# A change to a kernel

A Trainium2 kernel in Tile. Each change is traced through the code before it is run; then its result is given, and at the end why.

## The inputs

From the reference program:

~~~python
kernel_name = 'mk_conv_seq_d2_conv_nhwc128_c3e75e'
~~~

The reference program's inputs, by name, type and shape:

~~~text
x: float32 [8, 128, 128, 128]
L0_conv_w_qkv: float32 [128, 384]
L0_conv_w_out: float32 [128, 128]
L0_conv_b_out: float32 [128]
L0_conv_gamma: float32 [128]
L0_conv_beta: float32 [128]
L1_conv_Win: float32 [128, 512]
L1_conv_conv_w: float32 [256, 1, 3, 3]
L1_conv_conv_b: float32 [256]
L1_conv_Wxproj: float32 [256, 10]
L1_conv_dt_weight: float32 [4, 256, 8]
L1_conv_A_log: float32 [1024, 1]
L1_conv_D_param: float32 [1024]
L1_conv_dt_bias: float32 [1024]
L1_conv_gamma: float32 [256]
L1_conv_beta: float32 [256]
L1_conv_Wout: float32 [256, 128]
~~~

## The kernel

This version passes the check below. Parts that the changes do not touch are left out, as marked.

~~~python
from contextlib import ExitStack, contextmanager
import concourse.bass as bass
import concourse.tile as tile
from concourse import mybir
from concourse.masks import make_identity
from concourse._compat import with_exitstack
F32 = mybir.dt.float32
BF16 = mybir.dt.bfloat16
AF = mybir.ActivationFunctionType
ALU = mybir.AluOpType
AX = mybir.AxisListType
PSUM = bass.MemoryType.PSUM
DRAM = bass.MemoryType.DRAM
P = 128
B = 8
H = W = 128
L = H * W
NH, HD = 4, 32
NC2 = 2
R = 8
K = 4
GW = 4
GN = GW * H
NG = W // GW
CH = 1024
CW = CH // H
NCH = L // CH
EPS0 = 1e-3
EPS1 = 1e-5
NAT, TURN = 0, 1
def split3(nc, parts, x):
    for j in range(3):
        nc.vector.tensor_copy(parts[j], x)
        if j < 2:
            nc.vector.tensor_tensor(x, x, parts[j], ALU.subtract)
def pipeline(n, stages):
    for t in range(n + max(lag for lag, _ in stages)):
        for lag, stage in stages:
            if 0 <= t - lag < n:
                stage(t - lag)
def deepest_first(*stages):
    return [(i, s) for i, s in reversed(list(enumerate(stages)))]
@contextmanager
def in_order(tc):
    bb = tc.nc.cur_bb
    first = len(bb.bb.instructions)
    yield
    assert tc.nc.cur_bb is bb
    info = mybir.DependencyInfo(mybir.DependencyClass.NoSync, mybir.DependencyReason.DATA)
    last = {}
    for i in bb.bb.instructions[first:]:
        if i.engine in last:
            tc.add_manual_dep(i, last[i.engine].name, info, reason="in_order")
        last[i.engine] = i
@with_exitstack
def layer0(ctx: ExitStack, tc, xT, w_qkv, w_out, b_out, gamma, beta, win, x1, zs):
    nc = tc.nc
    const = ctx.enter_context(tc.tile_pool(name="l0c", bufs=1))
    xp = ctx.enter_context(tc.tile_pool(name="l0x", bufs=2))
    wp = ctx.enter_context(tc.tile_pool(name="l0w", bufs=3))
    sm = ctx.enter_context(tc.tile_pool(name="l0s", bufs=4))
    ps = ctx.enter_context(tc.tile_pool(name="l0p", bufs=7, space=PSUM))
    psc = ctx.enter_context(tc.tile_pool(name="l0pc", bufs=1, space=PSUM))
    ident = const.tile([P, P], F32, name="ident")
    make_identity(nc, ident)
    ones = const.tile([P, P], F32, name="ones")
    nc.vector.memset(ones, 1.0)
    half = const.tile([P, GW], F32, name="half")
    nc.vector.memset(half, -0.5)
    wq = const.tile([P, 3 * P], F32, name="wq")
    nc.sync.dma_start(wq, w_qkv)
    wz = const.tile([P, NC2 * P], F32, name="wz")
    nc.sync.dma_start(wz, win[:, NC2 * P :])
    wo = const.tile([P, P], F32, name="wo")
    nc.sync.dma_start(wo, w_out)
    bb = const.tile([P, GW, P], F32, name="bb")
    for i in range(GW):
        nc.sync.dma_start(bb[:, i, :], b_out.to_broadcast([P, P]))
    gb = const.tile([P, 2], F32, name="gb")
    nc.sync.dma_start(gb[:, 0:1], gamma)
    nc.sync.dma_start(gb[:, 1:2], beta)
    mean = const.tile([P, 2], F32, name="mean")
# ... lines 83 to 88 left out
    for i in range(3):
        vt = const.tile([P, GW, P + 1], F32, name=f"vt{i}")
        nc.vector.memset(vt[:, :, P : P + 1], 1.0)
        vts.append(vt)
    for i in range(2):
        cn = const.tile([P, P], F32, name=f"ctxn{i}")
        nc.vector.memset(cn, 0.0)
        ctxs.append(cn)
    def load(b):
        x = xp.tile([P, W, H], F32, name="x")
        for i in range(8):
            s = slice(16 * i, 16 * i + 16)
            nc.sync.dma_start(x[:, s, :], xT[b, :, s, :])
        return x
    def gate(b, x, g):
        v = x.rearrange("p w h -> p h w") if b % K >= 2 else x
        z = wp.tile([P, NC2, GW, P], F32, name="z", bufs=2)
        for c in range(NC2):
            pz = ps.tile([P, GW, P], F32, name="pz", tag="ps")
            nc.tensor.matmul(
                pz, wz[:, c * P : c * P + P], v[:, g * GW : (g + 1) * GW, :], start=True, stop=True
            )
            nc.scalar.activation(z[:, c], pz, AF.Silu)
        dst = zs[b].rearrange("c p l -> p c l")[:, :, g * GN : g * GN + GN]
        nc.sync.dma_start(dst, z.rearrange("p c w h -> p c (w h)"))
    def row_max(x, gate_of):
        mx = sm.tile([P, NG], F32, name="mx", bufs=2)
        for g in range(NG):
            pk = ps.tile([P, GW, P], F32, name="pk", tag="ps")
            for i in range(GW):
                nc.tensor.matmul(pk[:, i, :], x[:, g * GW + i, :], wq[:, P : 2 * P], start=True, stop=True)
            nc.vector.tensor_reduce(mx[:, g : g + 1], pk, AX.XY, ALU.max)
            if gate_of:
                gate(*gate_of, g)
        m = sm.tile([P, 1], F32, name="m")
        nc.vector.tensor_reduce(m, mx, AX.X, ALU.max)
        dg = sm.tile([P, P], F32, name="dg", bufs=2)
        nc.vector.tensor_scalar(dg, ident, m, None, ALU.mult)
        pm = ps.tile([P, P], F32, name="pm", tag="ps")
        nc.tensor.matmul(pm, ones, dg, start=True, stop=True)
        mb = sm.tile([P, 1, P], F32, name="mb", bufs=2)
        nc.scalar.copy(mb[:, 0, :], pm)
        return mb
    def context(b, x, mb):
        pc = psc.tile([P, P + 1], F32, name="pc")
        eks = {}
        def project(g):
            xg = x[:, g * GW : (g + 1) * GW, :]
            pk = ps.tile([P, GW, P], F32, name="pkT", tag="ps")
            nc.tensor.matmul(pk, wq[:, P : 2 * P], xg, start=True, stop=True)
            pv = ps.tile([P, GW, P], F32, name="pvT", tag="ps")
            nc.tensor.matmul(pv, wq[:, 2 * P : 3 * P], xg, start=True, stop=True)
            eks[g] = ek = wp.tile([P, GW, P], F32, name="ek")
            nc.vector.tensor_tensor(ek, pk, mb.to_broadcast([P, GW, P]), ALU.subtract)
            nc.scalar.copy(vts[g % 3][:, :, 0:P], pv)
            nc.scalar.activation(ek, ek, AF.Exp)
        def add(g):
            ek = eks.pop(g)
            for i in range(GW):
                nc.tensor.matmul(
                    pc, ek[:, i, :], vts[g % 3][:, i, :],
                    start=(g == 0 and i == 0), stop=(g == NG - 1 and i == GW - 1),
                )
        pipeline(NG, deepest_first(project, add))
        rs = sm.tile([P, 1], F32, name="rs")
        nc.vector.reciprocal(rs, pc[:, P : P + 1])
        cn = ctxs[b % 2]
        for h in range(NH):
            s = slice(HD * h, HD * h + HD)
            nc.vector.tensor_scalar(cn[s, s], pc[s, s], rs[s, :], HD**-0.5, ALU.mult, ALU.mult)
        return cn
    def attend(b, x, cn):
        qs, gs, os, vs = {}, {}, {}, {}
        def query(g):
            pq = ps.tile([P, GW * NH, HD], F32, name="pq", tag="ps")
            nc.tensor.matmul(pq, wq[:, 0:P], x[:, g * GW : (g + 1) * GW, :], start=True, stop=True)
            qm = sm.tile([P, GW * NH, 1], F32, name="qm")
            nc.vector.tensor_reduce(qm, pq, AX.X, ALU.max)
            qs[g] = q = wp.tile([P, GW * NH, HD], F32, name="q", bufs=4)
            nc.vector.tensor_tensor(q, pq, qm.to_broadcast([P, GW * NH, HD]), ALU.subtract)
            nc.scalar.activation(q, q, AF.Exp)
        def normalize(g):
            q = qs[g]
            t = sm.tile([P, GW * NH, 1], F32, name="qs")
            nc.vector.tensor_reduce(t, q, AX.X, ALU.add)
            nc.vector.reciprocal(t, t)
            nc.gpsimd.tensor_tensor(q, q, t.to_broadcast([P, GW * NH, HD]), ALU.mult)
        def through_wo(g):
            q = qs.pop(g).rearrange("p (w n) d -> p w (n d)", w=GW)
            pg = ps.tile([P, GW, P], F32, name="pg", tag="ps")
            for i in range(GW):
                nc.tensor.matmul(pg[:, i, :], q[:, i, :], wo, start=True, stop=True)
            gs[g] = gt = wp.tile([P, GW, P], F32, name="gt")
            nc.scalar.copy(gt, pg)
        def through_context(g):
            po = ps.tile([P, GW, P], F32, name="po", tag="ps")
            nc.tensor.matmul(po, cn, gs.pop(g), start=True, stop=True)
            os[g] = o = wp.tile([P, GW, P], F32, name="o", bufs=5)
            nc.vector.tensor_tensor(o, po, bb, ALU.add)
            vs[g] = sq = wp.tile([P, GW, P], F32, name="sq")
            nc.scalar.activation(sq, o, AF.Square)
        def variance(g):
            var = sm.tile([P, GW], F32, name="var")
            nc.vector.tensor_reduce(var, vs[g], AX.X, ALU.add)
            nc.gpsimd.tensor_scalar(var, var, 1.0 / P, EPS0, ALU.mult, ALU.add)
            vs[g] = rstd = sm.tile([P, GW, 1], F32, name="rstd")
            nc.gpsimd.tensor_tensor(rstd[:, :, 0], var, half, ALU.pow)
        def scale(g):
            o = os[g]
            nc.vector.tensor_tensor(o, o, vs.pop(g).to_broadcast([P, GW, P]), ALU.mult)
        def finish(g):
            o = os.pop(g)
            pt = ps.tile([P, GW, P], F32, name="pt", tag="ps")
            for i in range(GW):
                nc.tensor.transpose(pt[:, i, :], o[:, i, :], ident)
            y = wp.tile([P, GW, P], F32, name="x1t")
            nc.scalar.activation(y, pt, AF.Identity, bias=gb[:, 1:2], scale=gb[:, 0:1])
            xg = x[:, g * GW : (g + 1) * GW, :]
            nc.gpsimd.tensor_tensor(xg, y, xg, ALU.add)
            if g % 2 == 1:
                t = x[:, (g - 1) * GW : (g + 1) * GW, :].rearrange("p w h -> p (w h)")
                nc.sync.dma_start(x1[b][:, (g - 1) * GN : (g + 1) * GN], t)
        pipeline(
            NG,
            deepest_first(query, normalize, through_wo, through_context, variance, scale, finish),
        )
    x, before = load(0), None
    for b in range(B):
        mb = row_max(x, before)
        nxt = load(b + 1) if b + 1 < B else None
        cn = context(b, x, mb)
        attend(b, x, cn)
        x, before = nxt, (b, x)
    for g in range(NG):
        gate(*before, g)
@with_exitstack
def layer1_front(ctx: ExitStack, tc, x1, win, conv_w, conv_b, wxp, d_par, ubs, xds, xps, gs):
    nc = tc.nc
    const = ctx.enter_context(tc.tile_pool(name="l1c", bufs=1))
    big = ctx.enter_context(tc.tile_pool(name="l1b", bufs=1))
    io = ctx.enter_context(tc.tile_pool(name="l1i", bufs=2))
    wp = ctx.enter_context(tc.tile_pool(name="l1w", bufs=6))
    ps = ctx.enter_context(tc.tile_pool(name="l1p", bufs=4, space=PSUM))
    ident = const.tile([P, P], F32, name="ident1")
    make_identity(nc, ident)
    bsel = const.tile([P, P], F32, name="bsel")
    nc.vector.tensor_copy(bsel, ident[:, R : R + 1].to_broadcast([P, P]))
    one3 = const.tile([3, P], BF16, name="one3")
    nc.vector.memset(one3, 1.0)
    wi = const.tile([P, 4 * P], F32, name="wi")
    nc.sync.dma_start(wi, win)
    cw = const.tile([P, NC2, 9], F32, name="cw")
    nc.sync.dma_start(cw, conv_w.rearrange("(c p) t -> p c t", p=P))
    cb = const.tile([P, NC2], F32, name="cb")
    nc.sync.dma_start(cb, conv_b.rearrange("(c p) o -> p (c o)", p=P))
    wx = const.tile([P, NC2, R + 2], F32, name="wx")
    nc.sync.dma_start(wx, wxp.rearrange("(c p) r -> p c r", p=P))
    sd = const.tile([P, K, NC2], F32, name="sd")
    nc.sync.dma_start(sd, d_par.rearrange("(k c p) o -> p k (c o)", p=P, c=NC2))
    xbs, xdt = [], []
    for i in range(2):
        xb = const.tile([P, NC2, CW + 2, H + 2], F32, name=f"xb{i}")
        nc.gpsimd.memset(xb, 0.0)
        xbs.append(xb)
        xd = const.tile([P, CH], F32, name=f"xd{i}")
        nc.gpsimd.memset(xd, 0.0)
        xdt.append(xd)
    ures = big.tile([P, NC2, L], F32, name="ures")
    uturn = ures.rearrange("p c (w h) -> p c h w", h=H)
    def natural(b):
        x1s, xd, accs = {}, {}, {}
        def load(g):
            x1s[g] = t = io.tile([P, CH], F32, name="x1t", bufs=1)
            nc.sync.dma_start(t, x1[b][:, g * CH : g * CH + CH])
        def project(g):
            x = x1s.pop(g)
            xb = xbs[g % 2]
            for c in range(NC2):
                px = ps.tile([P, CW, H], F32, name="pxb", tag="ps")
                for hf in range(2):
                    nc.tensor.matmul(
                        px[:, hf * 4 : hf * 4 + 4, :], wi[:, c * P : c * P + P],
                        x[:, hf * 512 : hf * 512 + 512], start=True, stop=True,
                    )
                nc.scalar.copy(xb[:, c, 1 : CW + 1, 1 : H + 1], px)
            inner = slice(1, H + 1)
            if g == 0:
                nc.gpsimd.memset(xb[:, :, 0, :], 0.0)
            else:
                old = xbs[(g - 1) % 2]
                nc.scalar.copy(old[:, :, CW + 1, inner], xb[:, :, 1, inner])
                nc.scalar.copy(xb[:, :, 0, inner], old[:, :, CW, inner])
            if g == NCH - 1:
                nc.gpsimd.memset(xb[:, :, CW + 1, :], 0.0)
        def at(g, c, dw, dh):
            return xbs[g % 2][:, c, 1 + dw : 1 + dw + CW, 1 + dh : 1 + dh + H]
        def conv_back(g):
            accs[g] = []
            for c in range(NC2):
                acc = wp.tile([P, CW, H], F32, name="acc", tag="w")
                nc.scalar.activation(acc, at(g, c, 0, 0), AF.Copy, scale=cw[:, c, 4:5])
                for dh in (-1, 0, 1):
                    t = 3 * (dh + 1)
                    tap = io.tile([P, CW, H], F32, name="tap", bufs=3)
                    nc.scalar.activation(tap, at(g, c, -1, dh), AF.Copy, scale=cw[:, c, t : t + 1])
                    nc.gpsimd.tensor_tensor(acc, acc, tap, ALU.add)
                accs[g].append(acc)
        def conv_next(g):
            for c, acc in enumerate(accs[g]):
                for dw, dh in ((0, -1), (0, 1), (1, -1), (1, 0), (1, 1)):
                    t = 3 * (dh + 1) + dw + 1
                    nc.vector.scalar_tensor_tensor(
                        acc, at(g, c, dw, dh), cw[:, c, t : t + 1], acc, ALU.mult, ALU.add
                    )
        def finish(g):
            for c, acc in enumerate(accs.pop(g)):
                u = ures[:, c, g * CH : g * CH + CH]
                nc.scalar.activation(u, acc.rearrange("p w h -> p (w h)"), AF.Silu, bias=cb[:, c : c + 1])
        def by_rows(g):
            px = ps.tile([P, CH], F32, name="px", tag="ps")
            for hf in range(2):
                s = slice(hf * 512, hf * 512 + 512)
                for c in range(NC2):
                    u = ures[:, c, g * CH + hf * 512 : g * CH + hf * 512 + 512]
                    nc.tensor.matmul(px[0 : R + 2, s], wx[:, c, :], u, start=(c == 0), stop=(c == NC2 - 1))
            xd[g] = t = xdt[g % 2]
            nc.scalar.copy(t[0 : R + 2, :], px[0 : R + 2, :])
            nc.sync.dma_start(xds[b][:, g * CH : g * CH + CH], t[0 : R + 2, :])
        def by_b(g):
            t = xd.pop(g)
            pb = ps.tile([P, CH], F32, name="pb", tag="ps")
            for hf in range(2):
                s = slice(hf * 512, hf * 512 + 512)
                nc.tensor.matmul(pb[:, s], bsel, t[:, s], start=True, stop=True)
            for c in range(NC2):
                ub = wp.tile([P, CH], F32, name="ub", tag="w")
                nc.vector.tensor_tensor(ub, ures[:, c, g * CH : g * CH + CH], pb, ALU.mult)
                nc.sync.dma_start(ubs[b, NAT, c][:, g * CH : g * CH + CH], ub)
        pipeline(
            NCH,
            [
                (0, load), (2, conv_back), (3, finish), (5, by_b),
                (1, project), (4, by_rows), (2, conv_next),
            ],
        )
    def split(b):
        half = (R + 2) // 2
        for i in range(2):
            r = slice(i * half, i * half + half)
            x = wp.tile([P, half, H], F32, name="xw", tag="w")
            nc.sync.dma_start(x, xds[b].rearrange("r (w h) -> w r h", h=H)[:, r, :])
            pt = ps.tile([P, half, P], F32, name="ptx", tag="ps")
            for j in range(half):
                nc.tensor.transpose(pt[:, j, :], x[:, j, :], ident)
            y = wp.tile([P, half, W], F32, name="xh", tag="w")
            nc.scalar.copy(y, pt)
            for order, v in ((TURN, y), (NAT, x)):
                q = io.tile([P, 3, half, P], BF16, name="parts", tag="tap", bufs=3)
                split3(nc, [q[:, j] for j in range(3)], v)
                dst = xps[b, order].rearrange("j r (a e) -> a j r e", e=P)
                for j in range(3):
                    nc.sync.dma_start(dst[:, j, r, :], q[:, j])
    def turned(b):
        g, s = b % 2, b // 2
        def uf(c, i):
            m = NCH - 1 - i if s % 2 == 1 else i
            if s >= 2:
                v = uturn[:, c, m * CW : m * CW + CW, :]
            else:
                v = ures[:, c, m * CH : m * CH + CH].rearrange("p (a b) -> p a b", b=H)
            return v[:, ::-1, ::-1] if s % 2 == 1 else v
        def sums(i):
            for c in range(NC2):
                t = wp.tile([P, CW, H], F32, name="g", tag="w")
                d = sd[:, s, c : c + 1]
                dst = gs[g, c][:, i * CH : i * CH + CH].rearrange("p (a b) -> p a b", b=H)
                if s == 0:
                    nc.scalar.activation(t, uf(c, i), AF.Copy, scale=d)
                else:
                    nc.sync.dma_start(t, dst)
                    nc.vector.scalar_tensor_tensor(t, uf(c, i), d, t, ALU.mult, ALU.add)
                nc.sync.dma_start(dst, t)
        def by_b(i):
            br = io.tile([3, CH], BF16, name="br", tag="z")
            nc.sync.dma_start(br, xps[b, TURN, :, R, i * CH : i * CH + CH])
            pb = ps.tile([P, CW, W], F32, name="pbt", tag="ps")
            for hf in range(2):
                nc.tensor.matmul(
                    pb[:, hf * 4 : hf * 4 + 4, :], one3, br[:, hf * 512 : hf * 512 + 512],
                    start=True, stop=True,
                )
            for c in range(NC2):
                ub = wp.tile([P, CW, W], F32, name="ubt", tag="w")
                nc.vector.tensor_tensor(ub, uturn[:, c, i * CW : i * CW + CW, :], pb, ALU.mult)
                nc.sync.dma_start(ubs[b, TURN, c][:, i * CH : i * CH + CH], ub.rearrange("p h w -> p (h w)"))
        split(b)
        for i in range(NCH):
            sums(i)
        for i in range(NCH):
            by_b(i)
    for b in range(B):
        natural(b)
        turned(b)
@with_exitstack
def layer1_scan(ctx: ExitStack, tc, ubs, xps, zs, gs, dtw, dtb, a_log, gamma, beta, w_out, out):
    nc = tc.nc
    const = ctx.enter_context(tc.tile_pool(name="l2c", bufs=1))
    big = ctx.enter_context(tc.tile_pool(name="l2b", bufs=1))
    wp = ctx.enter_context(tc.tile_pool(name="l2w", bufs=3))
    sm = ctx.enter_context(tc.tile_pool(name="l2s", bufs=4))
    px = ctx.enter_context(tc.tile_pool(name="l2px", bufs=3, space=PSUM))
    pe = ctx.enter_context(tc.tile_pool(name="l2pe", bufs=1, space=PSUM))
    dram = ctx.enter_context(tc.tile_pool(name="l2d", bufs=1, space=DRAM))
    tc.strict_bb_all_engine_barrier()
    sa = const.tile([P, K, NC2], F32, name="sa")
    nc.sync.dma_start(sa, a_log.rearrange("(k c p) o -> p k (c o)", p=P, c=NC2))
    nc.scalar.activation(sa, sa, AF.Exp)
    nc.vector.tensor_scalar(sa, sa, -1.0, None, ALU.mult)
    D2 = 2 * P
    wparts = dram.tile([3, R, K, D2], BF16, name="wparts")
    bparts = dram.tile([3, K, D2], BF16, name="bparts")
    for dst, src, rows in ((wparts, dtw.rearrange("k r d -> r k d"), R), (bparts, dtb.rearrange("o (k d) -> o k d", d=D2), 1)):
        x = wp.tile([rows, K, D2], F32, name="w32", tag="sp", bufs=3)
        nc.sync.dma_start(x, src)
        q = wp.tile([rows, 3, K, D2], BF16, name="w16", tag="ub", bufs=4)
        split3(nc, [q[:, j] for j in range(3)], x)
        for j in range(3):
            if rows == 1:
                nc.sync.dma_start(dst[j : j + 1], q[:, j])
            else:
                nc.sync.dma_start(dst[j], q[:, j])
    NR = R + 2
    half = const.tile([P, GW, 2], F32, name="half2")
    nc.vector.memset(half, -0.5)
    rws, dws = [], []
    for i in range(3):
        t = const.tile([P, CH], BF16, name=f"rows{i}")
        nc.gpsimd.memset(t, 0.0)
        nc.gpsimd.memset(t[64:96, :], 1.0)
        rws.append(t)
    for i in range(2):
        t = const.tile([P, D2], BF16, name=f"dtw{i}")
        nc.gpsimd.memset(t, 0.0)
        dws.append(t)
    csel = const.tile([P, P], BF16, name="csel")
    nc.gpsimd.memset(csel, 0.0)
    nc.gpsimd.memset(csel[96:99, :], 1.0)
    wg = const.tile([P, NC2, P], F32, name="wg")
    nc.sync.dma_start(wg, w_out.rearrange("(c p) m -> p c m", p=P))
    gb = const.tile([P, 2, NC2], F32, name="gb2")
    nc.sync.dma_start(gb[:, 0, :], gamma.rearrange("(c p) o -> p (c o)", p=P))
    nc.sync.dma_start(gb[:, 1, :], beta.rearrange("(c p) o -> p (c o)", p=P))
    means = wp.tile([P, P], F32, name="means", tag="r", bufs=2)
    nc.vector.memset(means, 1.0 / (NC2 * P))
    mean = const.tile([P, 32], F32, name="mean2")
    nc.vector.memset(mean, 0.0)
    nc.vector.memset(mean[:, 0:1], 1.0 / (NC2 * P))
    sel = const.tile([P, NC2, 2], F32, name="sel")
    nc.vector.memset(sel, 0.0)
    for j in range(2):
        for hf in range(2):
            at = 32 * (2 * j + hf)
            nc.vector.memset(sel[at : at + 1, hf, j : j + 1], 1.0)
    pb = pe.tile([P, P], F32, name="pbw", tag="pt")
    for c in range(NC2):
        bt = wp.tile([P, P], F32, name="bt", tag="z", bufs=5)
        nc.vector.tensor_copy(bt, gb[:, 1, c : c + 1].to_broadcast([P, P]))
        nc.tensor.matmul(pb, bt, wg[:, c, :], start=(c == 0), stop=(c == NC2 - 1))
    bw = const.tile([P, P], F32, name="bw")
    nc.vector.tensor_copy(bw, pb)
    for c in range(NC2):
        nc.vector.tensor_scalar(wg[:, c, :], wg[:, c, :], gb[:, 0, c : c + 1], None, ALU.mult)
    pb = pe.tile([P, P], F32, name="pbm", tag="pt")
    for c in range(NC2):
        nc.tensor.matmul(pb, means, wg[:, c, :], start=(c == 0), stop=(c == NC2 - 1))
    for c in range(NC2):
        nc.vector.tensor_tensor(wg[:, c, :], wg[:, c, :], pb, ALU.subtract)
    y = big.tile([P, NC2, L], F32, name="y")
    yturn = y.rearrange("p c (w h) -> p c h w", h=H)
    class Slot:
        def __init__(self, n, o, s):
            self.o, self.s = o, s
            self.b, self.k = o // 4 + 2 * s, o % 4
            self.back = self.k % 2 == 1
            self.order = NAT if self.k >= 2 else TURN
            self.dt_image, dt_dir = 2 * self.k + self.b // 4, self.b % 4
            self.dt_order = NAT if dt_dir >= 2 else TURN
            self.dt_turned_back = self.back != (dt_dir % 2 == 1)
            self.y_turned = (self.order == TURN) != (s >= 2)
            self.y_back = s % 2 == 1
            self.dw = dws[n % 2]
        def weights(self):
            w = self.dw
            for i in range(3):
                for j in range(3):
                    at = NR * (3 * j + i)
                    nc.sync.dma_start(w[at : at + R, :], wparts[j, :, self.k, :])
            nc.sync.dma_start(w[9 * NR : 9 * NR + 3, :], bparts[:, self.s, :])
        def at(self, i):
            return NCH - 1 - i if self.back else i
        def y_at(self, i, hf):
            m = 2 * self.at(i) + hf
            if self.y_back:
                m = 2 * NCH - 1 - m
            if self.y_turned:
                v = yturn[:, :, m * GW : m * GW + GW, :]
            else:
                v = y[:, :, m * GN : m * GN + GN].rearrange("p c (a b) -> p c a b", b=H)
            return v[:, :, ::-1, ::-1] if self.y_back else v
    units = []
    for o in range(B):
        for s in ([3, 0, 1, 2] if o % 4 < 2 else [1, 2, 3, 0]):
            sl = Slot(len(units) // NCH, o, s)
            units += [(sl, i) for i in range(NCH)]
    ubt, sp, da, st = {}, {}, {}, {}
    def fill_y(o, m):
        nc.sync.dma_start(y[:, :, m * CH : m * CH + CH], gs[o // 4].rearrange("c p l -> p c l")[:, :, m * CH : m * CH + CH])
    def load_rows(n):
        sl, i = units[n]
        m = sl.at(i)
        if i == 0:
            sl.weights()
        rw = rws[n % 3]
        md = NCH - 1 - m if sl.dt_turned_back else m
        src = xps[sl.dt_image, sl.dt_order].rearrange("j r l -> (j r) l")
        for j in range(3):
            nc.sync.dma_start(rw[3 * NR * j : 3 * NR * j + 3 * NR, :], src[:, md * CH : md * CH + CH])
        nc.sync.dma_start(rw[96:99, :], xps[sl.b, sl.order, :, R + 1, m * CH : m * CH + CH])
    def load(n):
        sl, i = units[n]
        m = sl.at(i)
        ubt[n] = wp.tile([P, NC2, CH], F32, name="ubt", tag="ub", bufs=4)
        nc.sync.dma_start(ubt[n], ubs[sl.b, sl.order].rearrange("c p l -> p c l")[:, :, m * CH : m * CH + CH])
    def delta(n, c):
        sl, i = units[n]
        rw = rws[n % 3]
        da[n, c] = p = px.tile([P, CH], F32, name="px")
        for hf in range(2):
            if sl.dt_turned_back:
                src = rw[:, (1 - hf) * 512 : (1 - hf) * 512 + 512][:, ::-1]
            else:
                src = rw[:, hf * 512 : hf * 512 + 512]
            nc.tensor.matmul(p[:, hf * 512 : hf * 512 + 512], sl.dw[:, c * P : c * P + P], src, start=True, stop=True)
    def soften(n, c):
        sp[n, c] = t = wp.tile([P, CH], F32, name="sp", tag="sp", bufs=3)
        nc.scalar.activation(t, da[n, c], AF.Softplus)
    def decay(n, c):
        sl, i = units[n]
        nc.scalar.activation(da[n, c], sp[n, c], AF.Exp, scale=sa[:, sl.s, c : c + 1])
    def weigh(n, c):
        nc.gpsimd.tensor_tensor(ubt[n][:, c, :], ubt[n][:, c, :], sp.pop((n, c)), ALU.mult)
    def scan(n, c):
        sl, i = units[n]
        x, e = da[n, c], ubt[n][:, c, :]
        start = 0.0 if i == 0 else st[n - 1][:, c : c + 1]
        if sl.back:
            nc.vector.tensor_tensor_scan(e[:, ::-1], x[:, ::-1], e[:, ::-1], start, ALU.mult, ALU.add)
        else:
            nc.vector.tensor_tensor_scan(e, x, e, start, ALU.mult, ALU.add)
    def state(n):
        sl, i = units[n]
        st.pop(n - 1, None)
        if i < NCH - 1:
            st[n] = t = sm.tile([P, NC2], F32, name="state")
            at = 0 if sl.back else CH - 1
            nc.vector.tensor_reduce(t, ubt[n][:, :, at : at + 1], AX.X, ALU.max)
    cps, ts = {}, {}
    def spread(n, hf, tag):
        cps[n, hf] = p = pe.tile([P, 1, GN], F32, name="pc", tag=tag)
        nc.tensor.matmul(p[:, 0, :], csel, rws[n % 3][:, hf * 512 : hf * 512 + 512], start=True, stop=True)
# ... lines 559 to 572 left out
    def gather(n):
        sl, i = units[n]
        if n in ts:
            v = sl.y_at(i, 0).rearrange("p c a b -> p c b a")
            nc.vector.tensor_tensor(v, v, ts.pop(n), ALU.add)
    def add(n, hf):
        sl, i = units[n]
        if hf == 0 and sl.y_turned:
            return
        h = ubt[n][:, :, hf * 512 : hf * 512 + 512].rearrange("p c (a b) -> p c a b", b=H)
        v = sl.y_at(i, hf)
        for c in range(NC2):
            nc.gpsimd.tensor_tensor(v[:, c], v[:, c], h[:, c], ALU.add)
        if hf == 1:
            ubt.pop(n)
    zt, rst, pts = {}, {}, {}
    def piece(m, hf):
        return y[:, :, (2 * m + hf) * GN : (2 * m + hf + 1) * GN]
    def mirrored(o, m, hf):
        p = 2 * m + hf
        return 2 * NCH - 1 - p if o % 2 == 1 else p
    def fetch(o, m, hf):
        zt[m, hf] = z = wp.tile([P, NC2, GN], F32, name="z", bufs=5)
        p = mirrored(o, m, hf)
        nc.sync.dma_start(z, zs[o].rearrange("c p l -> p c l")[:, :, p * GN : p * GN + GN])
    def gate(o, m, hf):
        z, ym = zt[m, hf], piece(m, hf)
        nc.vector.tensor_tensor(z, ym[:, :, ::-1] if o % 2 == 1 else ym, z, ALU.mult)
        nc.scalar.activation(ym, z, AF.Square)
    def moments(o, m):
        pm = pe.tile([P, GN], F32, name="pm", tag="pt")
# ... lines 604 to 611 left out
        sr = wp.tile([P, GN], F32, name="sr", bufs=1)
        nc.scalar.copy(sr, pm)
        pts[m] = p = pe.tile([P, GW, NC2, 2], F32, name="pq", tag="pt")
        for w in range(GW):
            nc.tensor.matmul(p[:, w], sr[:, w * H : w * H + H], sel, start=True, stop=True)
    def deviation(o, m):
        mv = sm.tile([P, GW, NC2, 2], F32, name="mv")
        nc.vector.tensor_copy(mv, pts.pop(m))
        rst[m] = rstd = sm.tile([P, GW, NC2], F32, name="rstd")
        nc.vector.tensor_tensor(rstd, mv[:, :, :, 0], mv[:, :, :, 0], ALU.mult)
        nc.vector.tensor_tensor(rstd, mv[:, :, :, 1], rstd, ALU.subtract)
        nc.vector.tensor_scalar(rstd, rstd, 0.0, EPS1, ALU.max, ALU.add)
        nc.gpsimd.tensor_tensor(rstd, rstd, half, ALU.pow)
    def project(o, m, hf):
        z = zt.pop((m, hf))
        pts[m, hf] = po = pe.tile([P, GW, P], F32, name="po", tag="pt")
        for w in range(GW):
            for c in range(NC2):
                nc.tensor.matmul(po[:, w, :], z[:, c, w * H : w * H + H], wg[:, c, :], start=(c == 0), stop=(c == NC2 - 1))
    def store(o, m, hf):
        po, rstd = pts.pop((m, hf)), rst[m]
        r = wp.tile([P, GW, P], F32, name="r", bufs=2)
        for w in range(GW):
            nc.vector.scalar_tensor_tensor(r[:, w, :], po[:, w, :], rstd[:, w, hf : hf + 1], bw, ALU.mult, ALU.add)
        s = slice(mirrored(o, m, hf) * GW, mirrored(o, m, hf) * GW + GW)
        dst = out[o].rearrange("a e c -> e a c") if o % 4 >= 2 else out[o]
        nc.sync.dma_start(dst[:, s, :], r)
    after = {}
# ... lines 640 to 650 left out
    def tail(t):
        for stage, args in after.pop(t, []):
            stage(*args)
    for m in range(NCH):
        fill_y(0, NCH - 1 - m)
    N = len(units)
    def step(n):
        live = 0 <= n < N
        then = n + 1 < N
        before = 1 <= n <= N
        if before:
            emit(n - 1, 0)
            if 2 * n in busy:
                spread(n - 1, 1, "pc")
            emit(n - 1, 1)
            gather(n - 1)
        if n + 2 < N:
            load_rows(n + 2)
        if live:
            for c in range(NC2):
                decay(n, c)
            for c in range(NC2):
                weigh(n, c)
        if then:
            delta(n + 1, 0)
        tail(2 * n)
        if live:
            for c in range(NC2):
                scan(n, c)
            state(n)
        if then:
            soften(n + 1, 0)
            delta(n + 1, 1)
            soften(n + 1, 1)
        if live:
            spread(n, 0, "pc")
            if 2 * n + 2 not in busy:
                spread(n, 1, "pt")
        if before:
            add(n - 1, 0)
        tail(2 * n + 1)
        if before:
            add(n - 1, 1)
        if n + 3 < N:
            load(n + 3)
# ... lines 696 to 707 left out
def tile_kernel(ctx: ExitStack, tc, a, out):
    dram = ctx.enter_context(tc.tile_pool(name="dram", bufs=1, space=DRAM))
    x1 = dram.tile([B, P, L], F32, name="x1")
    ubs = dram.tile([B, 2, NC2, P, L], F32, name="ubs")
    xds = dram.tile([B, R + 2, L], F32, name="xds")
    xps = dram.tile([B, 2, 3, R + 2, L], BF16, name="xps")
    zs = dram.tile([B, NC2, P, L], F32, name="zs")
    gs = dram.tile([2, NC2, P, L], F32, name="gs")
# ... lines 716 to 727 left out
_ROWS = ("L0_conv_b_out", "L1_conv_dt_bias")
_COLUMNS = (
# ... lines 730 to 732 left out
def _laid_out(name, v):
    if name == "x":
        return v.transpose(0, 3, 2, 1)
    if name == "L1_conv_dt_weight":
        return v.transpose(0, 2, 1)
    if name == "L1_conv_conv_w":
        return v.reshape(v.shape[0], 9)
    if name in _ROWS:
        return v.reshape(1, -1)
    if name in _COLUMNS:
        return v.reshape(-1, 1)
    return v
def kernel(**inputs):
# ... lines 746 to 750 left out
    for name, v in inputs.items():
        v = np.ascontiguousarray(_laid_out(name, np.asarray(v)))
        arrays[f"in_{name}"] = v
        args[name] = nc.dram_tensor(f"in_{name}", v.shape, mybir.dt.from_np(v.dtype), kind="ExternalInput").ap()
    out = nc.dram_tensor("out_0", (B, H, W, P), F32, kind="ExternalOutput").ap()
# ... lines 756 to 760 left out
~~~

## The check

Each version is built for the chip and then run in the instruction-level simulator with its race detector on. The run must end, and the outputs must be finite and agree with the reference within bounds. A version can fail by a data race, a semaphore race, a deadlock, NaN or inf, wrong values, a read of memory that it has not written, or a refusal by the build. The simulator fills memory that was never written with NaN and refuses most reads of bytes that still belong to an earlier tile. Tile gives a tile its slot at its first write; tiles of one tag take their slots in the order in which the code first writes them, while other ready work may be reordered; a deadlock over slots is found when the kernel is built. The race detector takes semaphore waits and drains, with what follows from them, as order. Queue order serves between TensorE's matmuls and transposes, except in the row-tile case below; on another engine it does not order a compute instruction's write after an earlier compute instruction's read, whatever the distance. It also counts as data races, when nothing orders them, two engines on one PSUM bank and 32-partition quadrant, reads included; two matmuls from different row tiles of one tiling mode into one bank and quadrant; and two Pool instructions in which different Q7 cores both read or both write the same 16 partitions, the cores being counted from each operand's start partition. A wait on an engine's compute instruction covers its earlier compute instructions. Most reads of SBUF or PSUM bytes last written under another tensor's name are refused, padding included.

## Change 1, to the kernel above

~~~diff
--- before.py
+++ after.py
@@ -226,169 +226,273 @@
     nc = tc.nc
     const = ctx.enter_context(tc.tile_pool(name="l1c", bufs=1))
     big = ctx.enter_context(tc.tile_pool(name="l1b", bufs=1))
-    io = ctx.enter_context(tc.tile_pool(name="l1i", bufs=2))
-    wp = ctx.enter_context(tc.tile_pool(name="l1w", bufs=6))
-    ps = ctx.enter_context(tc.tile_pool(name="l1p", bufs=4, space=PSUM))
+    wp = ctx.enter_context(tc.tile_pool(name="l1w", bufs=3))
+    pa = ctx.enter_context(tc.tile_pool(name="l1pa", bufs=2, space=PSUM))
+    pj = ctx.enter_context(tc.tile_pool(name="l1pj", bufs=1, space=PSUM))
+    pm = ctx.enter_context(tc.tile_pool(name="l1pm", bufs=2, space=PSUM))
+    ON_PE = ((1, -1), (1, 1))
+    ON_ACT = ((-1, -1), (-1, 0), (-1, 1))
+    ON_DVE = ((0, -1), (0, 0), (0, 1), (1, 0))
+    def tap(dw, dh):
+        return 3 * (dh + 1) + dw + 1
     ident = const.tile([P, P], F32, name="ident1")
     make_identity(nc, ident)
-    bsel = const.tile([P, P], F32, name="bsel")
-    nc.vector.tensor_copy(bsel, ident[:, R : R + 1].to_broadcast([P, P]))
     one3 = const.tile([3, P], BF16, name="one3")
     nc.vector.memset(one3, 1.0)
-    wi = const.tile([P, 4 * P], F32, name="wi")
-    nc.sync.dma_start(wi, win)
     cw = const.tile([P, NC2, 9], F32, name="cw")
     nc.sync.dma_start(cw, conv_w.rearrange("(c p) t -> p c t", p=P))
     cb = const.tile([P, NC2], F32, name="cb")
     nc.sync.dma_start(cb, conv_b.rearrange("(c p) o -> p (c o)", p=P))
-    wx = const.tile([P, NC2, R + 2], F32, name="wx")
-    nc.sync.dma_start(wx, wxp.rearrange("(c p) r -> p c r", p=P))
+    wx = const.tile([P, NC2, 32], F32, name="wx")
+    nc.vector.memset(wx, 0.0)
+    nc.sync.dma_start(wx[:, :, 0 : R + 2], wxp.rearrange("(c p) r -> p c r", p=P))
+    bsel = const.tile([P, 2, P], F32, name="bsel")
+    for hf in range(2):
+        nc.vector.tensor_copy(bsel[:, hf, :], ident[:, 32 * hf + R : 32 * hf + R + 1].to_broadcast([P, P]))
     sd = const.tile([P, K, NC2], F32, name="sd")
     nc.sync.dma_start(sd, d_par.rearrange("(k c p) o -> p k (c o)", p=P, c=NC2))
-    xbs, xdt = [], []
+    wi = const.tile([P, NC2, P], F32, name="wi")
+    nc.sync.dma_start(wi, win[:, 0 : NC2 * P].rearrange("p (c m) -> p c m", c=NC2))
+    wt = const.tile([P, len(ON_PE), NC2, P], F32, name="wt")
+    ones = wp.tile([P, P], F32, name="ones1", tag="tb")
+    nc.vector.memset(ones, 1.0)
+    for j, d in enumerate(ON_PE):
+        for c in range(NC2):
+            dg = wp.tile([P, P], F32, name="dg1", tag="ta")
+            nc.vector.tensor_scalar(dg, ident, cw[:, c, tap(*d) : tap(*d) + 1], None, ALU.mult)
+            p = pm.tile([P, P], F32, name="pw", tag="m")
+            nc.tensor.matmul(p, ones, dg, start=True, stop=True)
+            nc.vector.tensor_tensor(wt[:, j, c, :], wi[:, c, :], p, ALU.mult)
+    xins, xbs, xdt = [], [], []
+    for i in range(3):
+        xi = const.tile([P, CW + 1, H + 2], F32, name=f"xi{i}")
+        nc.gpsimd.memset(xi, 0.0)
+        xins.append(xi)
     for i in range(2):
         xb = const.tile([P, NC2, CW + 2, H + 2], F32, name=f"xb{i}")
         nc.gpsimd.memset(xb, 0.0)
         xbs.append(xb)
-        xd = const.tile([P, CH], F32, name=f"xd{i}")
+        xd = const.tile([P, 512], F32, name=f"xd{i}")
         nc.gpsimd.memset(xd, 0.0)
         xdt.append(xd)
     ures = big.tile([P, NC2, L], F32, name="ures")
     uturn = ures.rearrange("p c (w h) -> p c h w", h=H)
-    def natural(b):
-        x1s, xd, accs = {}, {}, {}
-        def load(g):
-            x1s[g] = t = io.tile([P, CH], F32, name="x1t", bufs=1)
-            nc.sync.dma_start(t, x1[b][:, g * CH : g * CH + CH])
-        def project(g):
-            x = x1s.pop(g)
-            xb = xbs[g % 2]
+    inner = slice(1, H + 1)
+    N = B * NCH
+    accs, sums, pxs, prs, pbs, gls = {}, {}, {}, {}, {}, {}
+    def load(n):
+        b, g = divmod(n, NCH)
+        x = xins[n % 3]
+        cols = CW + 1 if g < NCH - 1 else CW
+        src = x1[b].rearrange("c (w h) -> c w h", h=H)[:, g * CW : g * CW + cols, :]
+        nc.sync.dma_start(x[:, 0:cols, inner], src)
+        if g == NCH - 1:
+            nc.gpsimd.memset(x[:, CW, :], 0.0)
+    def project(n, c):
+        pxs[n, c] = px = pj.tile([P, CW, H], F32, name="pxb", tag="pj")
+        for hf in range(2):
+            nc.tensor.matmul(
+                px[:, hf * 4 : hf * 4 + 4, :], wi[:, c, :], xins[n % 3][:, hf * 4 : hf * 4 + 4, inner],
+                start=True, stop=True,
+            )
+    def place(n, c):
+        g = n % NCH
+        xb, old = xbs[n % 2], xbs[(n - 1) % 2]
+        nc.scalar.copy(xb[:, c, 1 : CW + 1, inner], pxs.pop((n, c)))
+        if g == 0:
+            nc.gpsimd.memset(xb[:, c, 0, :], 0.0)
+        else:
+            nc.scalar.copy(old[:, c, CW + 1, inner], xb[:, c, 1, inner])
+            nc.scalar.copy(xb[:, c, 0, inner], old[:, c, CW, inner])
+        if g == NCH - 1:
+            nc.gpsimd.memset(xb[:, c, CW + 1, :], 0.0)
+    def at(n, c, dw, dh):
+        return xbs[n % 2][:, c, 1 + dw : 1 + dw + CW, 1 + dh : 1 + dh + H]
+    def taps_pe(n, c):
+        accs[n, c] = acc = pa.tile([P, CW, H], F32, name="acc", tag="acc")
+        for hf in range(2):
+            s = slice(hf * 4, hf * 4 + 4)
+            for j, (dw, dh) in enumerate(ON_PE):
+                x = xins[n % 3][:, hf * 4 + dw : hf * 4 + dw + 4, 1 + dh : 1 + dh + H]
+                nc.tensor.matmul(acc[:, s, :], wt[:, j, c, :], x, start=(j == 0), stop=(j == len(ON_PE) - 1))
+    def taps_act(n, c):
+        for j, d in enumerate(ON_ACT):
+            t = wp.tile([P, CW, H], F32, name="tap", tag="tb" if j else "ta")
+            nc.scalar.activation(t, at(n, c, *d), AF.Copy, scale=cw[:, c, tap(*d) : tap(*d) + 1])
+            if j:
+                nc.gpsimd.tensor_tensor(sums[n, c], sums[n, c], t, ALU.add)
+            else:
+                sums[n, c] = t
+    def taps_dve(n, c):
+        acc = accs[n, c]
+        for d in ON_DVE:
+            nc.vector.scalar_tensor_tensor(
+                acc, at(n, c, *d), cw[:, c, tap(*d) : tap(*d) + 1], acc, ALU.mult, ALU.add
+            )
+        nc.vector.tensor_tensor(acc, sums.pop((n, c)), acc, ALU.add)
+    def silu(n, c):
+        g = n % NCH
+        u = ures[:, c, g * CH : g * CH + CH]
+        nc.scalar.activation(u, accs.pop((n, c)).rearrange("p w h -> p (w h)"), AF.Silu, bias=cb[:, c : c + 1])
+    def rows(n):
+        g = n % NCH
+        prs[n] = p = pm.tile([2 * 32, 512], F32, name="pr", tag="m")
+        for c in range(NC2):
+            for hf in range(2):
+                u = ures[:, c, g * CH + hf * 512 : g * CH + hf * 512 + 512]
+                nc.tensor.matmul(p[32 * hf : 32 * hf + 32, :], wx[:, c, :], u, start=(c == 0), stop=(c == NC2 - 1))
+    def keep_rows(n):
+        b, g = divmod(n, NCH)
+        t = xdt[n % 2]
+        nc.scalar.copy(t[0:64, :], prs.pop(n))
+        for hf in range(2):
+            s = slice(g * CH + hf * 512, g * CH + hf * 512 + 512)
+            nc.sync.dma_start(xds[b][:, s], t[32 * hf : 32 * hf + R + 2, :])
+    def spread(n, hf):
+        pbs[n, hf] = p = pm.tile([P, 1, 512], F32, name="pb", tag="m")
+        nc.tensor.matmul(p[:, 0, :], bsel[:, hf, :], xdt[n % 2], start=True, stop=True)
+    def by_b(n):
+        b, g = divmod(n, NCH)
+        dst = ubs[b, NAT].rearrange("c p l -> p c l")
+        for hf in range(2):
+            s = slice(g * CH + hf * 512, g * CH + hf * 512 + 512)
+            u = ures[:, :, s]
+            ub = u if b < 4 else wp.tile([P, NC2, 512], F32, name="ub", tag="d", bufs=2)
+            nc.vector.tensor_tensor(ub, u, pbs.pop((n, hf)).to_broadcast([P, NC2, 512]), ALU.mult)
+            nc.sync.dma_start(dst[:, :, s], ub)
+    def sums_at(b, c, i):
+        return gs[b % 2, c][:, i * CH : i * CH + CH]
+    def load_sum(n, c):
+        b, g = divmod(n, NCH)
+        if b // 2 == 1:
+            gls[n, c] = gl = wp.tile([P, CH], F32, name="gl", tag="d", bufs=2)
+            nc.sync.dma_start(gl, sums_at(b, c, NCH - 1 - g))
+    def sum_d(n):
+        b, g = divmod(n, NCH)
+        s = b // 2
+        if s >= 2:
+            return
+        for c in range(NC2):
+            t = wp.tile([P, CH], F32, name="du", tag="tb")
+            nc.scalar.activation(t, ures[:, c, g * CH : g * CH + CH], AF.Copy, scale=sd[:, s, c : c + 1])
+            if s == 0:
+                nc.sync.dma_start(sums_at(b, c, g), t)
+            else:
+                gl = gls.pop((n, c))
+                nc.gpsimd.tensor_tensor(gl, gl, t[:, ::-1], ALU.add)
+                nc.sync.dma_start(sums_at(b, c, NCH - 1 - g), gl)
+    def split(b, i):
+        half = (R + 2) // 2
+        r = slice(i * half, i * half + half)
+        x = wp.tile([P, half, H], F32, name="xw", tag="ta")
+        nc.sync.dma_start(x, xds[b].rearrange("r (w h) -> w r h", h=H)[:, r, :])
+        pt = pj.tile([P, half, P], F32, name="ptx", tag="pj")
+        for j in range(half):
+            nc.tensor.transpose(pt[:, j, :], x[:, j, :], ident)
+        y = wp.tile([P, half, W], F32, name="xh", tag="ta")
+        nc.scalar.copy(y, pt)
+        for order, v in ((TURN, y), (NAT, x)):
+            q = wp.tile([P, 3, half, P], BF16, name="parts", tag="tb")
+            split3(nc, [q[:, j] for j in range(3)], v)
+            dst = xps[b, order].rearrange("j r (a e) -> a j r e", e=P)
+            for j in range(3):
+                nc.sync.dma_start(dst[:, j, r, :], q[:, j])
+    def turn(b):
+        for i in range(NCH):
             for c in range(NC2):
-                px = ps.tile([P, CW, H], F32, name="pxb", tag="ps")
-                for hf in range(2):
-                    nc.tensor.matmul(
-                        px[:, hf * 4 : hf * 4 + 4, :], wi[:, c * P : c * P + P],
-                        x[:, hf * 512 : hf * 512 + 512], start=True, stop=True,
-                    )
-                nc.scalar.copy(xb[:, c, 1 : CW + 1, 1 : H + 1], px)
-            inner = slice(1, H + 1)
-            if g == 0:
-                nc.gpsimd.memset(xb[:, :, 0, :], 0.0)
-            else:
-                old = xbs[(g - 1) % 2]
-                nc.scalar.copy(old[:, :, CW + 1, inner], xb[:, :, 1, inner])
-                nc.scalar.copy(xb[:, :, 0, inner], old[:, :, CW, inner])
-            if g == NCH - 1:
-                nc.gpsimd.memset(xb[:, :, CW + 1, :], 0.0)
-        def at(g, c, dw, dh):
-            return xbs[g % 2][:, c, 1 + dw : 1 + dw + CW, 1 + dh : 1 + dh + H]
-        def conv_back(g):
-            accs[g] = []
+                ub = wp.tile([P, CW, W], F32, name="ubt", tag="tb")
+                copy = nc.scalar.copy if (NC2 * i + c) % 5 in (1, 3) else nc.vector.tensor_copy
+                copy(ub, uturn[:, c, i * CW : i * CW + CW, :])
+                nc.sync.dma_start(ubs[b, TURN, c][:, i * CH : i * CH + CH], ub.rearrange("p h w -> p (h w)"))
+    def turn_sums(b, i):
+        s = b // 2
+        m = NCH - 1 - i if s % 2 == 1 else i
+        for c in range(NC2):
+            gl = wp.tile([P, CW, W], F32, name="glt", tag="d", bufs=2)
+            dst = sums_at(b, c, i).rearrange("p (a e) -> p a e", e=W)
+            nc.sync.dma_start(gl, dst)
+            t = wp.tile([P, CW, W], F32, name="dut", tag="tb")
+            nc.scalar.activation(t, uturn[:, c, m * CW : m * CW + CW, :], AF.Copy, scale=sd[:, s, c : c + 1])
+            nc.gpsimd.tensor_tensor(gl, gl, t[:, ::-1, ::-1] if s % 2 == 1 else t, ALU.add)
+            nc.sync.dma_start(dst, gl)
+    def turn_b(b, i):
+        br = wp.tile([3, CH], BF16, name="br", bufs=1)
+        nc.sync.dma_start(br, xps[b, TURN, :, R, i * CH : i * CH + CH])
+        dst = ubs[b, TURN].rearrange("c p l -> p c l")
+        for hf in range(2):
+            pb = pm.tile([P, 1, CW // 2, W], F32, name="pbt", tag="m")
+            nc.tensor.matmul(pb[:, 0], one3, br[:, hf * 512 : hf * 512 + 512], start=True, stop=True)
+            ub = wp.tile([P, NC2, CW // 2, W], F32, name="ubt", tag="ta")
+            a = i * CW + hf * CW // 2
+            nc.vector.tensor_tensor(
+                ub, uturn[:, :, a : a + CW // 2, :], pb.to_broadcast([P, NC2, CW // 2, W]), ALU.mult
+            )
+            s = slice(i * CH + hf * 512, i * CH + hf * 512 + 512)
+            nc.sync.dma_start(dst[:, :, s], ub.rearrange("p c h w -> p c (h w)"))
+    def turned(b):
+        if b < 4:
+            turn(b)
+            return
+        for i in range(NCH + 4):
+            if i < NCH:
+                turn_sums(b, i)
+            if i in (1, 2):
+                split(b, i - 1)
+            if i >= 4:
+                turn_b(b, i - 4)
+    def step(n):
+        live, then, later, before = 0 <= n < N, 0 <= n + 1 < N, 0 <= n + 2 < N, 1 <= n <= N
+        b, g = divmod(n, NCH)
+        if live:
+            taps_dve(n, 0)
+        if before:
+            keep_rows(n - 1)
+        if then:
+            project(n + 1, 1)
+            place(n + 1, 1)
+        if live:
+            taps_pe(n, 1)
+        if before:
+            for hf in range(2):
+                spread(n - 1, hf)
+        if before and g == 0:
+            by_b(n - 1)
+            turned(b - 1)
+        if then:
+            taps_act(n + 1, 0)
+        if live:
+            silu(n, 0)
+        if then:
+            taps_pe(n + 1, 0)
+        if later:
+            project(n + 2, 0)
+        if then:
+            taps_act(n + 1, 1)
+        if live:
+            taps_dve(n, 1)
+        if before and g != 0:
+            by_b(n - 1)
+        if live:
+            silu(n, 1)
+        if later:
+            place(n + 2, 0)
+        if live:
+            rows(n)
+            sum_d(n)
+        if before and b >= 1 and b <= 4 and g in (1, 2):
+            split(b - 1, g - 1)
+        if 0 <= n + 3 < N:
+            load(n + 3)
+        if then:
             for c in range(NC2):
-                acc = wp.tile([P, CW, H], F32, name="acc", tag="w")
-                nc.scalar.activation(acc, at(g, c, 0, 0), AF.Copy, scale=cw[:, c, 4:5])
-                for dh in (-1, 0, 1):
-                    t = 3 * (dh + 1)
-                    tap = io.tile([P, CW, H], F32, name="tap", bufs=3)
-                    nc.scalar.activation(tap, at(g, c, -1, dh), AF.Copy, scale=cw[:, c, t : t + 1])
-                    nc.gpsimd.tensor_tensor(acc, acc, tap, ALU.add)
-                accs[g].append(acc)
-        def conv_next(g):
-            for c, acc in enumerate(accs[g]):
-                for dw, dh in ((0, -1), (0, 1), (1, -1), (1, 0), (1, 1)):
-                    t = 3 * (dh + 1) + dw + 1
-                    nc.vector.scalar_tensor_tensor(
-                        acc, at(g, c, dw, dh), cw[:, c, t : t + 1], acc, ALU.mult, ALU.add
-                    )
-        def finish(g):
-            for c, acc in enumerate(accs.pop(g)):
-                u = ures[:, c, g * CH : g * CH + CH]
-                nc.scalar.activation(u, acc.rearrange("p w h -> p (w h)"), AF.Silu, bias=cb[:, c : c + 1])
-        def by_rows(g):
-            px = ps.tile([P, CH], F32, name="px", tag="ps")
-            for hf in range(2):
-                s = slice(hf * 512, hf * 512 + 512)
-                for c in range(NC2):
-                    u = ures[:, c, g * CH + hf * 512 : g * CH + hf * 512 + 512]
-                    nc.tensor.matmul(px[0 : R + 2, s], wx[:, c, :], u, start=(c == 0), stop=(c == NC2 - 1))
-            xd[g] = t = xdt[g % 2]
-            nc.scalar.copy(t[0 : R + 2, :], px[0 : R + 2, :])
-            nc.sync.dma_start(xds[b][:, g * CH : g * CH + CH], t[0 : R + 2, :])
-        def by_b(g):
-            t = xd.pop(g)
-            pb = ps.tile([P, CH], F32, name="pb", tag="ps")
-            for hf in range(2):
-                s = slice(hf * 512, hf * 512 + 512)
-                nc.tensor.matmul(pb[:, s], bsel, t[:, s], start=True, stop=True)
-            for c in range(NC2):
-                ub = wp.tile([P, CH], F32, name="ub", tag="w")
-                nc.vector.tensor_tensor(ub, ures[:, c, g * CH : g * CH + CH], pb, ALU.mult)
-                nc.sync.dma_start(ubs[b, NAT, c][:, g * CH : g * CH + CH], ub)
-        pipeline(
-            NCH,
-            [
-                (0, load), (2, conv_back), (3, finish), (5, by_b),
-                (1, project), (4, by_rows), (2, conv_next),
-            ],
-        )
-    def split(b):
-        half = (R + 2) // 2
-        for i in range(2):
-            r = slice(i * half, i * half + half)
-            x = wp.tile([P, half, H], F32, name="xw", tag="w")
-            nc.sync.dma_start(x, xds[b].rearrange("r (w h) -> w r h", h=H)[:, r, :])
-            pt = ps.tile([P, half, P], F32, name="ptx", tag="ps")
-            for j in range(half):
-                nc.tensor.transpose(pt[:, j, :], x[:, j, :], ident)
-            y = wp.tile([P, half, W], F32, name="xh", tag="w")
-            nc.scalar.copy(y, pt)
-            for order, v in ((TURN, y), (NAT, x)):
-                q = io.tile([P, 3, half, P], BF16, name="parts", tag="tap", bufs=3)
-                split3(nc, [q[:, j] for j in range(3)], v)
-                dst = xps[b, order].rearrange("j r (a e) -> a j r e", e=P)
-                for j in range(3):
-                    nc.sync.dma_start(dst[:, j, r, :], q[:, j])
-    def turned(b):
-        g, s = b % 2, b // 2
-        def uf(c, i):
-            m = NCH - 1 - i if s % 2 == 1 else i
-            if s >= 2:
-                v = uturn[:, c, m * CW : m * CW + CW, :]
-            else:
-                v = ures[:, c, m * CH : m * CH + CH].rearrange("p (a b) -> p a b", b=H)
-            return v[:, ::-1, ::-1] if s % 2 == 1 else v
-        def sums(i):
-            for c in range(NC2):
-                t = wp.tile([P, CW, H], F32, name="g", tag="w")
-                d = sd[:, s, c : c + 1]
-                dst = gs[g, c][:, i * CH : i * CH + CH].rearrange("p (a b) -> p a b", b=H)
-                if s == 0:
-                    nc.scalar.activation(t, uf(c, i), AF.Copy, scale=d)
-                else:
-                    nc.sync.dma_start(t, dst)
-                    nc.vector.scalar_tensor_tensor(t, uf(c, i), d, t, ALU.mult, ALU.add)
-                nc.sync.dma_start(dst, t)
-        def by_b(i):
-            br = io.tile([3, CH], BF16, name="br", tag="z")
-            nc.sync.dma_start(br, xps[b, TURN, :, R, i * CH : i * CH + CH])
-            pb = ps.tile([P, CW, W], F32, name="pbt", tag="ps")
-            for hf in range(2):
-                nc.tensor.matmul(
-                    pb[:, hf * 4 : hf * 4 + 4, :], one3, br[:, hf * 512 : hf * 512 + 512],
-                    start=True, stop=True,
-                )
-            for c in range(NC2):
-                ub = wp.tile([P, CW, W], F32, name="ubt", tag="w")
-                nc.vector.tensor_tensor(ub, uturn[:, c, i * CW : i * CW + CW, :], pb, ALU.mult)
-                nc.sync.dma_start(ubs[b, TURN, c][:, i * CH : i * CH + CH], ub.rearrange("p h w -> p (h w)"))
-        split(b)
-        for i in range(NCH):
-            sums(i)
-        for i in range(NCH):
-            by_b(i)
-    for b in range(B):
-        natural(b)
-        turned(b)
+                load_sum(n + 1, c)
+    with in_order(tc):
+        load(0)
+        load(1)
+        for c in range(NC2):
+            load_sum(0, c)
+        for n in range(-2, N + 1):
+            step(n)
 @with_exitstack
 def layer1_scan(ctx: ExitStack, tc, ubs, xps, zs, gs, dtw, dtb, a_log, gamma, beta, w_out, out):
     nc = tc.nc
~~~

### Trace

1. The hunk in order.
- Pools: `io`, `wp` (6) and `ps` (4) go. `wp` has bufs=3, and PSUM gets `pa` (2), `pj` (1) and `pm` (2).
- Constants: `bsel` is [P,2,P], `wx` is padded to 32 columns, `wi` is cut to two blocks, `wt` is new, three `xins` of [P,9,130] are new, and `xd` shrinks to 512.
- Convolution: two taps on TensorE into PSUM `acc`, three on ScalarE with Pool sums (tags "ta", "tb"), four on VectorE.
- `rows`/`keep_rows`/`spread`/`by_b`: half-chunks at partitions 0 and 32, with an in-place `by_b` for b < 4.
- `load_sum`/`sum_d`/`turn`/`turn_sums`/`turn_b`/`split`: tags "d", "ta", "tb", "m", "pj".
- `step(n)` for n from -2 to 128, all inside `in_order(tc)`.

2. PSUM space. `pa` holds 2 tiles of 4096 B = 4 banks, `pj` 1 tile of two banks = 2 (`ptx` is 5*128*4 = 2560 B, also two banks), and `pm` 2 tiles of one bank = 2. The total is 8 banks, exactly the 8 per partition. Transposes j = 0..3 fill the first bank of `ptx`, and j = 4 starts the second.

3. SBUF space, in bytes per partition. Small constants: ident 512, one3 256, cw 72, cb 8, wx 256, bsel 1024, sd 32, wi 1024, wt 2048 = 5232. xi 3*4680 = 14040, xb 2*10400 = 20800, xd 4096, ures 131072. The running sum is 175240. `wp`: ta 12288, tb 12288, d 8192, br 2048 = 34816. The total is 210056, roughly 210200 with padding. The Trainium skill's SBUF page gives about 208 KiB usable, which is 212992. It fits with about 2.7 KiB left.

4. Tap weights. `ones` transposed times `dg` gives p[k,m] = cw[m, c, tap], so `wt[k,j,c,m]` = wi*cw for output channel m. For (1,±1) at hf=1 the slice is rows 5..8 of 9 and h from 0 or 2 for 128 of 130: in bounds. `xins` has no left halo, so row index dw is the right shift. Its row 8 comes from the 9-column load, or from the memset at g = 15. The nine taps are covered once: 2 + 3 + 4.

5. Are the `xins` slots overwritten early? `load(n+3)` at the end of step n reuses slot n%3, whose last reader is `taps_pe(n, 1)` in the same step, earlier. Step -2 repeats `load(1)` with the same bytes, and Tile orders the two writes. No loss there.

6. Is `acc` legal? `scalar_tensor_tensor(acc, at(...), ..., acc, ...)` has one PSUM input and fp32 output on VectorE. The Pool adds touch only `sums` and `t`, both SBUF. For each bank the two TensorE taps are start then stop, before VectorE adds. No accumulation bit is relied on afterwards.

7. `rows` runs c outer and hf inner, so two groups are open in one bank. Outputs are partitions 0..31 and 32..63, separate quadrants. The Trainium skill's PSUM page clears bits only in the quadrants written, so the second start leaves the first group alone. Columns 10..31 of `wx` are memset to zero, so `keep_rows` reads 64 written partitions. `bsel[:, hf]` selects row 32*hf+8. Correct.

8. Does the in-place `by_b` spoil another reader? `rows(n)` and `sum_d(n)` run in step n, `by_b(n)` in step n+1. `turn` then copies u*B in the turned order, which is the wanted product. For b >= 4 a separate `ub` keeps `ures` plain for `turn_sums` and `turn_b`. At g == 0 `turned(b - 1)` comes before `silu(n, 0)` overwrites chunk 0.

9. Slots under `in_order`. Each engine is held to code order, so a tile's first write is safe if it needs only slots whose last access comes earlier in the code.
- "acc" (2): (n+1,0) replaces (n,0), whose `silu(n, 0)` is just before. Closed.
- "m" (2): pb1 replaces pr(n-1), already read by `keep_rows`; `rows(n)` replaces pb0, read by `by_b`. Closed.
- "pj" (1): each `project` is emptied by its `place` before the next `pj` tile; both `split` sites lie outside those spans.
- "d" (2): two `gl` for b = 2, 3 are consumed in the next `sum_d`; `by_b` takes "d" only for b >= 4.
- "tb" (3): all uses are short and closed in code order.

10. "ta" (3). `name="tap", tag="tb" if j else "ta"` puts each `sums[n, c]` in "ta", and it lives until `nc.vector.tensor_tensor(acc, sums.pop((n, c)), acc, ALU.add)`. In step n, `taps_act(n + 1, 0)` and `taps_act(n + 1, 1)` make S(n+1,0) and S(n+1,1). S(n,1) is still live until `taps_dve(n, 1)`, which makes three. The needed slot came from S(n,0), freed at the top of the step. The plain loop fits exactly.

11. Does `split` at the end of a step still fit? The first call is at n = 17 (b = 1, g = 1): `split(0, 0)`. By then `taps_dve(17, 0)` and `(17, 1)` have been issued. S(18,0) and S(18,1) are written and unread: their readers are `taps_dve(18, c)` in step 18. That occupies two slots.
`x = wp.tile(... name="xw", tag="ta")` takes the third. Next, `y = wp.tile(... name="xh", tag="ta")`, first written by `nc.scalar.copy(y, pt)`, needs a fourth. `xw` cannot be released, because `for order, v in ((TURN, y), (NAT, x))` reads `x` after `y`.

12. Could another order free a slot? `split3(..., y)` is on VectorE and precedes `split3(..., x)` and `taps_dve(18, 0)` in code; `in_order` chains them. So `xh` waits for S(18,0), S(18,1) or `xw`; every one of those releases waits for a VectorE instruction behind `split3(y)`; and that one waits for `xh`. The cycle is closed, on every schedule. `bufs=3` comes from the pool, and neither tile overrides it.

13. The other `split` site, inside `turned` at g == 0: `taps_dve(n, 0)` has run and `taps_act(n + 1, ...)` has not, so only S(n,1) is live. With `xw` and `xh` that is three. This site fits, which sets the shortage at the steps with g in (1, 2) for b from 1 to 4.

14. The unseen `kernel`/`tile_kernel` lines do not alter this function's slots. No earlier certain fault appeared in space, legality, values or ordering. The forecast is that the slot search stalls while the kernel is being built, at `xh` in step 17: four live "ta" tiles against three slots, with VectorE's fixed order preventing any release.

Verdict before the run: it deadlocks (chance of passing: 4 in 100).

### Result

The version deadlocked.

~~~text
DeadlockException: Deadlock detected!
Tile pxb_18392 (needed by I-18393, InstMatmult from kernel.py::294) is waiting for a slot of tag 'pj' of pool 'l1pj' (bufs=1); all of that tag's slots are held by ptx_18357.
Tile xh_18363 (needed by I-18364, InstTensorCopy from kernel.py::393) is waiting for a slot of tag 'ta' of pool 'l1w' (bufs=3); all of that tag's slots are held by tap_18306, tap_18323, xw_18355.
If the tiles on a line above must be live at the same time, raise bufs= for their tag or give some of them another tag.
  line 860, in kernel: with tile.TileContext(nc) as tc:
~~~

## Trying a fix

Step 11 found it: `xh_18363` is its fourth "ta" tile, behind `tap_18306`, `tap_18323` (the two unread sums) and `xw_18355`, with bufs=3. The `pxb_18392` line follows from it: `ptx_18357` keeps the single 'pj' slot until it is copied into `xh`.

~~~diff
--- before.py
+++ after.py
@@ -390,5 +390,5 @@
         for j in range(half):
             nc.tensor.transpose(pt[:, j, :], x[:, j, :], ident)
-        y = wp.tile([P, half, W], F32, name="xh", tag="ta")
+        y = wp.tile([P, half, W], F32, name="xh", tag="d", bufs=2)
         nc.scalar.copy(y, pt)
         for order, v in ((TURN, y), (NAT, x)):
~~~

"ta" then peaks at three. A fourth "ta" buffer would exceed the space. `xh`, 2560 B, fits a 4096 B "d" slot, adding nothing. At both `split` sites earlier "d" tiles have had their last use in code order, and `xh` is read by VectorE before the next `load_sum` or `turn_sums` can need its slot. The remaining risk is a race or wrong values hidden by the build failure. Chance of passing: 77 in 100.

The patched version passed the check.

The pass confirms that moving `xh` alone closes the stall, and the check found no second fault behind it; the patched version was not run on a chip. The patch cures the fault. It adds no slot and leaves the sums in place. It gives up a little freedom: the next `load_sum` may have to wait for `xh` to be read. Moving `xw` to "d" instead would also leave "ta" three tiles, though no run tested it.

## Why change 1 failed

Tiles that must be live together must not exceed `bufs` for their tag, and engines chained in code order cannot bring a later release forward: this follows from the code and the message. In the kernel before the change, `xw` and `xh` shared six slots of tag "w", and `split` came after all of `natural(b)` in the code, with no accumulators or sums held across it.

On a chip. The build stops while the instructions are being ordered, so no program exists and nothing reaches a chip.

The trace in hindsight. The forecast was right. Steps 10 to 12 decided it, and they hold. Step 9's count for "pj" holds too: the patched version passes with `ptx` and its tag unchanged. As the patch adds no slot, its pass also bears out step 3's conclusion that the change's pools fit. Step 13's count is consistent with the pass, but no run tested that site with `xh` still in "ta". No deciding step rested on left-out lines.

To carry over. When a software-pipelined loop with engines chained in code order gets an extra stage that shares a tag, count the tiles still unread at that stage's exact place, including those written for the next trip, and compare with `bufs`. If the count is larger, check whether every release that could free a slot waits for the new tile; one release that does not wait for it is enough to free a slot.
